# A change to a kernel

A Trainium2 kernel in raw Bass. Each change is traced through the code before it is run; then its result is given, and at the end why.

## The inputs

From the reference program:

~~~python
kernel_name = 'mk_gps_d2_gnn_r8_344d21'
~~~

The reference program's inputs, by name, type and shape:

~~~text
x: float32 [1250, 1024]
src: int32 [21250]
dst: int32 [21250]
L0_gnn_rms_w: float32 [1024]
L0_gnn_W_down: float32 [1024, 256]
L0_gnn_Wl: float32 [256, 256]
L0_gnn_Wr: float32 [256, 256]
L0_gnn_att: float32 [4, 64]
L0_gnn_W_up: float32 [256, 1024]
L0_mix_Wq: float32 [1024, 1024]
L0_mix_bq: float32 [1024]
L0_mix_Wk: float32 [1024, 1024]
L0_mix_bk: float32 [1024]
L0_mix_Wv: float32 [1024, 1024]
L0_mix_bv: float32 [1024]
L0_mix_Wo: float32 [1024, 1024]
L0_mix_bo: float32 [1024]
L0_ffn_gate_w: float32 [1024, 8]
L0_ffn_w1: float32 [8, 1024, 512]
L0_ffn_w2: float32 [8, 512, 1024]
L1_gnn_W_self0: float32 [1024, 1024]
L1_gnn_W_neigh0: float32 [1024, 1024]
L1_gnn_b0: float32 [1024]
L1_gnn_W_self1: float32 [1024, 1024]
L1_gnn_W_neigh1: float32 [1024, 1024]
L1_gnn_b1: float32 [1024]
L1_mix_w_qkv: float32 [1024, 3072]
L1_mix_w_o: float32 [1024, 1024]
L1_ffn_Wg: float32 [1024, 8]
L1_ffn_W1: float32 [8, 1024, 256]
L1_ffn_W2: float32 [8, 256, 1024]
~~~

## The kernel

This version passes the check below. Parts that the changes do not touch are left out, as marked.

~~~python
import math
import concourse.bass as bass
from concourse import mybir
from contextlib import ExitStack
F32 = mybir.dt.float32
F32R = mybir.dt.float32r
BF16 = mybir.dt.bfloat16
F16 = mybir.dt.float16
I32 = mybir.dt.int32
U32 = mybir.dt.uint32
ALU = mybir.AluOpType
ACT = mybir.ActivationFunctionType
AX = mybir.AxisListType
N = 1250
D = 1024
P = 128
R = 125
T = N // R
KD = D // P
CHUNKS = [(0, 418), (418, 416), (834, 416)]
SLAB = 256
NSLAB = D // SLAB
BANK = 512
# ... lines 24 to 26 left out
SPREAD = ((0, 112), (112, R))
LANDED = 16 * len(SPREAD)
def move_rows(eng, to, from_, sem):
    for a, b in SPREAD:
        eng.dma_start(to[a:b], from_[a:b]).then_inc(sem, 16)
class Link:
    def __init__(self, eng, sem, base=0):
        self.eng, self.sem, self.base, self.count = eng, sem, base, 0
# ... lines 35 to 39 left out
    def __init__(self, nc, name):
        self.nc, self.name, self.ctx, self.held = nc, name, ExitStack(), []
# ... lines 42 to 50 left out
    def ps(self, name, shape, dt=F32):
        return self.ctx.enter_context(self.nc.psum_tensor(f"{self.name}_{name}", shape, dt))
# ... lines 53 to 69 left out
    def __init__(self, ph, scores):
        self.hole = ph.sb("hole", [R, HOLE], F32)
        self.s_fill = ph.sem("filled")
        to = scores.rearrange("(t p s) h -> t p (s h)", p=R, s=N)
        self.left = [to[t][:, a * N:(a + 1) * N].rearrange("p (i c) -> p i c", c=HOLE)
                     for t in range(T) for a in range(HEADS)]
        self.count = LANDED * len(self.left)
# ... lines 77 to 80 left out
def norm_phase(nc, name, src, act_hi, act_lo, ident, dst=None, rms=None, normalize=True, load=None, counts=None):
# ... lines 82 to 90 left out
        pt = [ph.ps(f"pt{h}", [P, 2, BANK]) for h in range(2)]
        s_x = ph.sems("x_in", 2)
        s_var, s_dev, s_y = ph.sem("var"), ph.sem("dev"), ph.sem("y")
        s_tr, s_hi, s_lo = ph.sem("tr"), ph.sem("hi"), ph.sem("lo")
        s_out = ph.sems("out", 2)
        s_link, s_sq, s_rms, s_rdev = ph.sem("link"), ph.sem("sq"), ph.sem("rms"), ph.sem("rdev")
        rows = src.rearrange("(t p) c -> t p c", p=R)
# ... lines 98 to 159 left out
                def remainder(i):
                    for h in range(2):
                        dve.wait_ge(s_hi, 2 * i + h + 1)
                        for b in range(2):
                            cols = slice(4 * b, 4 * b + 4)
                            at = bass.ds(2 * R * i + R * h, R)
                            ins = dve.tensor_tensor(
                                act_lo[:, cols, at], pt[h][:, b, 0:4 * R].rearrange("p (k r) -> p k r", k=4),
                                act_hi[:, cols, at].bitcast(F32), ALU.subtract)
                        ins.then_inc(s_lo, 1)
# ... lines 170 to 234 left out
HEADS = 4
HD = HID // HEADS
EDGES = 21250
EDGE_COLS = EDGES // P
# ... lines 239 to 254 left out
def mm3(pe, out, lhs, rhs, first, last):
    pe.matmul(out, lhs[0], rhs[0], start=first, stop=False)
    pe.matmul(out, lhs[0], rhs[1], start=False, stop=False)
    return pe.matmul(out, lhs[1], rhs[0], start=False, stop=last)
class GatWeights:
    def __init__(self, ph, rms_w, w_down, wl, wr, att):
        self.sources = rms_w, w_down, wl, wr, att
        self.wd = ph.sb("wd", [P, KD, HID], F32)
        self.gain = ph.sb("gain", [P, KD], F32)
        self.wlr = ph.sb("wlr", [P, KH, 2 * HID], F32)
        self.attb = ph.sb("attb", [P, HID], F32)
        self.s_w, self.s_wlr, self.s_att = ph.sem("w"), ph.sem("wlr"), ph.sem("att")
    def load(self, sp):
        rms_w, w_down, wl, wr, att = self.sources
        sp.dma_start(self.wd[:, :, :], w_down.rearrange("(k p) n -> p k n", p=P)).then_inc(self.s_w, 16)
        sp.dma_start(self.gain[:, :], rms_w.rearrange("(k p) -> p k", p=P),
                     allow_slow_non_contiguous=True).then_inc(self.s_w, 16)
        for j, w in enumerate((wl, wr)):
            sp.dma_start(self.wlr[:, :, j * HID:(j + 1) * HID], w.rearrange("(k p) n -> p k n", p=P)).then_inc(self.s_wlr, 16)
        sp.dma_start(self.attb[:, :], att.rearrange("(o h) d -> o (h d)", o=1).to_broadcast([P, HID])).then_inc(self.s_att, 16)
# ... lines 275 to 278 left out
        wd_hi, wd_lo = (ph.sb(f"wd_{s}", [P, KD, HID], F32R) for s in ("hi", "lo"))
        wlr_hi, wlr_lo = (ph.sb(f"wlr_{s}", [P, KH, 2 * HID], F32R) for s in ("hi", "lo"))
        d_hi, d_lo = (ph.sb(f"down_{s}", [P, KH, N], F32R) for s in ("hi", "lo"))
# ... lines 282 to 285 left out
        lin_hi, lin_lo = (ph.sb(f"lin_{s}", [P, KH, 2 * HEADS], F32R) for s in ("hi", "lo"))
# ... lines 287 to 291 left out
        s_whi, s_wlo = ph.sem("whi"), ph.sem("wlo")
        s_mm, s_hi, s_lo = ph.sem("mm"), ph.sem("hi"), ph.sem("lo")
# ... lines 294 to 390 left out
    def __init__(self, ph, src, dst, att, xl, xr, scores, loops):
        self.src, self.dst, self.att, self.xl, self.xr = src, dst, att, xl, xr
        self.scores, self.loops, self.fill = scores, loops, None
        self.idx = ph.sb("idx", [P, 3, ET], I32)
        self.gl = ph.sb("gl", [P, RING, EB, ROW], F32)
        self.gr = ph.sb("gr", [P, RING, EB, ROW], F32)
        self.attb = ph.sb("attb", [P, HID], F32)
        self.e = ph.sb("e", [P, ET, HEADS], F32)
        self.s_idx, self.s_att, self.s_cell = ph.sem("idx"), ph.sem("att"), ph.sem("cell")
        self.s_e, self.s_sc = ph.sem("e"), ph.sem("sc")
        self.s_g, self.s_link = ph.sems("g", RING), ph.sem("link")
# ... lines 402 to 412 left out
    def vector(self, dve):
        idx, idf = self.idx, self.e[:, :, :].rearrange("p k h -> p (k h)")[:, 0:2 * ET].rearrange("p (j k) -> p j k", j=2)
        link = Link(dve, self.s_link)
        dve.wait_ge(self.s_idx, 2 * 16 * (2 + EB))
        dve.tensor_copy(idf[:, 0, :], idx[:, 0, :])
        link(dve.tensor_copy(idf[:, 1, :], idx[:, 1, :]))
        link(dve.scalar_tensor_tensor(idf[:, 1, :], idf[:, 1, :], float(N), idf[:, 0, :], ALU.mult, ALU.add))
        dve.tensor_copy(idx[:, 2, :], idf[:, 1, :]).then_inc(self.s_cell, 1)
        dve.wait_ge(self.s_att, 16)
        link(dve.tensor_scalar(self.attb[:, :], self.attb[:, :], 1.0 - SLOPE, None, ALU.mult))
        dve.wait_ge(self.s_cell, 1)
# ... lines 424 to 473 left out
    def __init__(self, edges, dve, first):
        self.edges, self.dve, self.u = edges, dve, first
# ... lines 476 to 495 left out
        self.src, self.dst, self.ident, self.edges, self.fill = src, dst, ident, edges, fill
        self.rows_i = ph.sb("rows_i", [PAIRS, 2, 2 * R], I32)
        self.rows = ph.sb("rows", [PAIRS, 2, 2 * R], F32)
# ... lines 499 to 508 left out
        self.before = ph.sb("before", [T, T], F32)
# ... lines 510 to 515 left out
        self.s_rows, self.s_f, self.s_tr, self.s_ends = ph.sem("rows"), ph.sem("f"), ph.sem("tr"), ph.sem("ends")
# ... lines 517 to 519 left out
    def load(self, sp):
        for j, a in enumerate((self.src, self.dst)):
            sp.dma_start(self.rows_i[:, j, :], a.rearrange("(q e) -> q e", e=2 * R)).then_inc(self.s_rows, 16)
        self.edges.sync(sp)
# ... lines 524 to 534 left out
        rows, ends, lim, span, out_of, pm = self.rows, self.ends, self.lim, self.span, self.out_of, self.pm
# ... lines 536 to 576 left out
        pm, rows, ones, span, before = self.pm, self.rows, self.ones, self.span, self.before
# ... lines 578 to 604 left out
        over = ph.sb("over", [R, 1], F32)
        s_over, s_heavy = ph.sem("over"), ph.sem("heavy")
        pa = ph.ps("pa", [R, 3, BANK])
        pt = ph.ps("pt", [R, 3, BANK])
        s_hot, s_used, s_a, s_cp = ph.sem("hot"), ph.sem("used"), ph.sem("a"), ph.sem("cp")
        s_at, s_sb, s_st, s_link = ph.sem("at"), ph.sem("sb"), ph.sem("st"), ph.sem("link")
# ... lines 611 to 711 left out
        gat = [ph.sb(f"gat_{s}", [P, KH, R], F32R) for s in ("hi", "lo")]
        raw = ph.sb("raw", [P, KH, D], F32)
        up = [ph.sb(f"up_{s}", [P, KH, D], F32R) for s in ("hi", "lo")]
        bb = ph.sb("bias", [R, D], F32)
        rows_sb = ph.sb("rows", [R, DEEP, D], F32)
        held = ph.sb("held", [R, 2, BANK], F32)
        pt = [ph.ps(f"pt{h}", [R, 3, BANK]) for h in range(2)]
        po = ph.ps("po", [R, BANK])
        pr = ph.ps("pr", [P, BANK])
        s_x, s_one = ph.sem("x"), ph.sem("one")
        s_sc, s_cnt, s_loop, s_top = ph.sems("sc", DEEP), ph.sems("cnt", DEEP), ph.sem("loop"), ph.sem("top")
        s_p, s_pt, s_w, s_o = ph.sem("p"), ph.sem("pt"), ph.sem("w"), ph.sem("o")
        s_res, s_rt, s_hi, s_lo, s_link = ph.sem("res"), ph.sem("rt"), ph.sem("hi"), ph.sem("lo"), ph.sem("link")
        s_raw, s_uhi, s_ulo, s_bias = ph.sem("raw"), ph.sem("uhi"), ph.sem("ulo"), ph.sem("bias")
        s_rows, s_biased, s_up, s_add, s_st = ph.sems("rows", DEEP), ph.sem("biased"), ph.sem("up"), ph.sem("add"), ph.sems("st", DEEP)
# ... lines 727 to 861 left out
                def rounded(t):
                    act.wait_ge(s_rt, t + 2)
                    act.activation(gat[0][:, :, :], turned, ACT.Copy).then_inc(s_hi, 1)
# ... lines 865 to 950 left out
PAIR = 2 * HD
# ... lines 952 to 958 left out
def mix_phase(nc, name, act_hi, act_lo, wq, wk, wv, biases, sum_eps, flip, ident, mixt, den_f, output, edges=None):
# ... lines 960 to 971 left out
    with Phase(nc, name) as ph:
        raw = ph.sb("raw", [P, 3 * D], F32)
        w_kv = [ph.sb(f"wkv_{s}", [P, KD, 2 * PAIR], F32R) for s in ("hi", "lo")]
        w_q = [ph.sb(f"wq_{s}", [P, KD, PAIR], F32R) for s in ("hi", "lo")]
        kv = [ph.sb(f"kv_{s}", [R, T, W3], F32R) for s in ("hi", "lo")]
        q = [ph.sb(f"q_{s}", [P, N], F32R) for s in ("hi", "lo")]
# ... lines 978 to 982 left out
        sums = [ph.sb(f"sums_{s}", [P, PAIR + MHEADS], F32R) for s in ("hi", "lo")]
# ... lines 984 to 996 left out
        s_y, s_val, s_lo, s_wlo, s_sum, s_slo = (ph.sem(x) for x in ("y", "val", "lo", "wlo", "sum", "slo"))
# ... lines 998 to 1016 left out
        at, used = {}, []
# ... lines 1018 to 1024 left out
        with nc.Block() as block:
# ... lines 1026 to 1076 left out
            def _(dve):
# ... lines 1078 to 1080 left out
                def start(g, kind, j):
                    if kind == "kv" and has_y:
                        U = unit(g, kind, j)
# ... lines 1084 to 1303 left out
class Turned:
    RINGS, HALVES = 4, 3
    def __init__(self, ph, src, act_hi, act_lo, ident, room, wide, s_room, s_done):
        self.rows, self.act_hi, self.act_lo, self.ident = src.rearrange("(t p) c -> t p c", p=R), act_hi, act_lo, ident
        self.room, self.wide, self.s_room, self.s_done = room, wide, s_room, s_done
        self.s_in = ph.sems("turn_in", self.RINGS)
        self.s_tr, self.s_hi, self.s_lo = ph.sem("turned"), ph.sem("turned_hi"), ph.sem("turned_lo")
    def tile(self, t):
        return self.room[0:R, t % self.RINGS, 0:D]
    def load(self, sp, t):
        if t >= self.RINGS:
            sp.wait_ge(self.s_tr, 2 * (t - self.RINGS) + 2)
        else:
            sp.wait_ge(self.s_room, KD)
        move_rows(sp, self.tile(t), self.rows[t], self.s_in[t % self.RINGS])
    def tensor(self, pe, t):
        pe.wait_ge(self.s_in[t % self.RINGS], LANDED * (t // self.RINGS + 1))
        for h in range(2):
            v = 2 * t + h
            if v >= self.HALVES:
                pe.wait_ge(self.s_lo, v - self.HALVES + 1)
            for k in range(4):
                at = (4 * h + k) * P
                ins = pe.transpose(self.wide[v % self.HALVES][:, k * R:(k + 1) * R], self.tile(t)[:, at:at + P],
                                   self.ident[0:R, 0:R])
            ins.then_inc(self.s_tr, 1)
# ... lines 1330 to 1337 left out
    def vector(self, dve, t):
        for h in range(2):
            v, cols = 2 * t + h, (slice(4 * h, 4 * h + 4), slice(t * R, (t + 1) * R))
            dve.wait_ge(self.s_hi, v + 1)
            dve.tensor_tensor(self.act_lo[:, cols[0], cols[1]],
                              self.wide[v % self.HALVES][:, 0:4 * R].rearrange("p (k r) -> p k r", k=4),
                              self.act_hi[:, cols[0], cols[1]].bitcast(F32), ALU.subtract).then_inc(self.s_lo, 1)
class OutputSlabs:
    def __init__(self, ph, wo, flip):
        self.wo, self.flip = wo, flip
        self.raw = ph.sb("raw", [P, 2 * D], F32)
        self.s_raw = ph.sem("raw")
    def load(self, sp, g):
        cols = slice(g * SLAB, (g + 1) * SLAB)
        if self.flip:
            to, slab = self.raw[:, :].rearrange("p (i k) -> p i k", i=2), self.wo[cols, :].rearrange("(i p) k -> p i k", p=P)
        else:
            to, slab = self.raw[:, :].rearrange("p (k n) -> p k n", n=SLAB), self.wo[:, cols].rearrange("(k p) n -> p k n", p=P)
        sp.dma_start(to, slab).then_inc(self.s_raw, 16)
def output_phase(nc, name, act_hi, act_lo, mixt, den_f, output, ident, resid, dst, edges=None, turn=None, load=None):
# ... lines 1358 to 1361 left out
    with Phase(nc, name) as ph:
        part = ph.sb("part", [P, DEEP, N], F32)
        z_f = ph.sb("z_f", [MHEADS, N], F32)
        z = [ph.sb(f"z_{s}", [MHEADS, N], F32R) for s in ("hi", "lo")]
        head_f = ph.sb("head_f", [MHEADS, D], F32)
        head = ph.sb("head", [MHEADS, D], F32R)
        w = [[ph.sb(f"w{h}_{s}", [P, KD, SLAB], F32R) for s in ("hi", "lo")] for h in range(2)]
# ... lines 1369 to 1374 left out
        s_z, s_zhi, s_zlo = ph.sem("z"), ph.sem("zhi"), ph.sem("zlo")
        s_w, s_whi, s_wlo = ph.sem("w"), ph.sem("whi"), ph.sem("wlo")
        s_res, s_mm, s_out, s_st = ph.sems("res", 2), ph.sem("mm"), ph.sem("out"), ph.sems("st", 2)
# ... lines 1378 to 1389 left out
        with nc.Block() as block:
            @block.sync
            def _(sp):
# ... lines 1393 to 1398 left out
                def rows(g):
                    cols = slice(g * SLAB, (g + 1) * SLAB)
# ... lines 1401 to 1409 left out
                for g in range(NSLAB):
# ... lines 1411 to 1418 left out
                    cols = slice(g * SLAB, (g + 1) * SLAB)
# ... lines 1420 to 1442 left out
            def _(dve):
                def split(g, c):
                    dve.wait_ge(s_whi, WC * g + c + 1)
                    whole, (hi, lo) = chunk(c, g % 2)
                    dve.tensor_tensor(lo, whole, hi.bitcast(F32), ALU.subtract).then_inc(s_wlo, 1)
# ... lines 1448 to 1498 left out
            def _(act):
                def split(g, c):
                    if flip:
                        act.wait_ge(s_w, WC * g + c + 1)
                    else:
                        act.wait_ge(s_raw, 16 * (g + 1))
                        if g >= 2:
                            act.wait_ge(s_mm, T * (g - 1))
                    whole, (hi, lo) = chunk(c, g % 2)
                    act.activation(hi, whole, ACT.Copy).then_inc(s_whi, 1)
# ... lines 1509 to 1523 left out
            def _(pe):
                def transpose(g, c):
# ... lines 1526 to 1532 left out
                    for k in range(4):
                        at = i * D + (4 * half + k) * P
# ... lines 1535 to 1594 left out
CAPR = CAP0 // LIST
# ... lines 1596 to 1616 left out
def gate_steps(ph, nc, ident):
# ... lines 1618 to 1623 left out
    ps = ph.ps("gates", [R, T, 2 * E_N])
# ... lines 1625 to 1674 left out
    def vector(dve):
        dve.wait_ge(s_under, 2)
        dve.tensor_copy(under[:, :], under_f[:, :]).then_inc(s_tri, 1)
# ... lines 1678 to 1680 left out
    def tensor(pe, out, mask):
        ins = pe.matmul(out[:, :, :], under[:, :], mask[:, :, :], start=True, stop=False)
        for t in range(T - 1):
            ins = pe.matmul(out[:, t + 1:, :], ones[:, :], mask[:, t, :].unsqueeze(1).to_broadcast([R, T - 1 - t, E_N]),
                            start=False, stop=t == T - 2)
        return ins
# ... lines 1687 to 1764 left out
        ins = pe.transpose(pt[:, t // 4, (t % 4) * R:(t % 4 + 1) * R], x[:, t, :], ident[0:R, 0:R])
# ... lines 1766 to 1769 left out
        ins = dve.tensor_copy(out[:, 4 * b * R:4 * b * R + n], pt[:, b, 0:n])
    return ins
class ExpertWeights:
    def __init__(self, ph, w1, w2):
        self.raw = ph.sb("raw", [P, 2, KD * H0], F32)
        self.s_raw = ph.sems("raw", 2)
        self.from_ = [lambda e: w1[e].rearrange("(k p) h -> p k h", p=P), lambda e: w2[e].rearrange("(k p) d -> p k d", p=P)]
        self.wide = (H0, D)
    def load(self, sp, e, j):
        sp.dma_start(self.raw[:, j, :].rearrange("p (k n) -> p k n", n=self.wide[j]), self.from_[j](e)).then_inc(self.s_raw[j], 16)
# ... lines 1780 to 1782 left out
        picked, before, p_pool, p_tensor, p_vector = pick_steps(ph, nc, prob, s_prob, CAP0)
# ... lines 1784 to 1867 left out
def expert_phase(nc, y, chosen, share, weights, ident, dst):
    with Phase(nc, "expert") as ph:
        rows = ph.sb("rows", [CAPR, 2, LIST, D], F32)
        x = [ph.sb(f"x_{s}", [P, KD, CAP0], F32R) for s in ("hi", "lo")]
        hid_f = ph.sb("hid_f", [P, 2, CAP0], F32)
        hid = [ph.sb(f"hid_{s}", [P, KH0, CAP0], F32R) for s in ("hi", "lo")]
        raw, s_raw = weights.raw, weights.s_raw
        a = [ph.sb(f"w1_{s}", [P, KD, H0], F32R) for s in ("hi", "lo")]
        b = [ph.sb(f"w2_{s}", [P, KH0, D], F32R) for s in ("hi", "lo")]
# ... lines 1877 to 1879 left out
        s_rows = ph.sems("rows", 2)
        s_ahi, s_alo, s_bhi, s_blo = ph.sem("ahi"), ph.sem("alo"), ph.sem("bhi"), ph.sem("blo")
        s_tr, s_xhi, s_xlo = ph.sem("tr"), ph.sem("xhi"), ph.sem("xlo")
        s_h, s_gelu, s_hhi, s_hlo = ph.sem("h"), ph.sem("gelu"), ph.sem("hhi"), ph.sem("hlo")
        s_o, s_out, s_add, s_turn = ph.sem("o"), ph.sem("out"), ph.sem("add"), ph.sem("turn")
# ... lines 1885 to 1887 left out
        with nc.Block() as block:
# ... lines 1889 to 1917 left out
            def _(dve):
                def split(e):
                    dve.wait_ge(s_ahi, e + 1)
                    dve.tensor_tensor(a[1][:, :, :].rearrange("p k h -> p (k h)"), raw[:, 0, :],
                                      a[0][:, :, :].rearrange("p k h -> p (k h)").bitcast(F32), ALU.subtract) \
                       .then_inc(s_alo, 1)
                def remainder(e, k):
                    dve.wait_ge(s_xhi, KD * e + k + 1)
                    dve.tensor_tensor(x[1][:, k, :], px[k % 4][:, 0:CAP0], x[0][:, k, :].bitcast(F32),
                                      ALU.subtract).then_inc(s_xlo, 1)
# ... lines 1928 to 1948 left out
                dve.sem_inc(s_out, NO)
# ... lines 1950 to 1956 left out
            def _(act):
                def split(e):
                    act.wait_ge(s_raw[0], 16 * e + 16)
                    act.activation(a[0][:, :, :].rearrange("p k h -> p (k h)"), raw[:, 0, :], ACT.Copy).then_inc(s_ahi, 1)
                def rounded(e, k):
                    act.wait_ge(s_tr, KD * e + k + 1)
                    act.activation(x[0][:, k, :], px[k % 4][:, 0:CAP0], ACT.Copy).then_inc(s_xhi, 1)
                def expert(e, last=False):
                    act.wait_ge(s_raw[1], 16 * e + 16)
                    act.activation(b[0][:, :, :].rearrange("p k d -> p (k d)"), raw[:, 1, :], ACT.Copy).then_inc(s_bhi, 1)
                    for m in range(KH0):
# ... lines 1968 to 1972 left out
                        act.activation(hid[0][:, m, :], hid_f[:, m % 2, :], ACT.Copy).then_inc(s_hhi, 1)
# ... lines 1974 to 1988 left out
            def _(pe):
                def transpose(e, h, turn, k):
# ... lines 1991 to 1997 left out
                    ins.then_inc(s_tr, 1)
                def expert(e, h, turn, last=False):
                    pe.wait_ge(s_xlo, KD * (e + 1))
                    pe.wait_ge(s_alo, e + 1)
                    for m in range(KH0):
                        cols = slice(m * P, (m + 1) * P)
# ... lines 2004 to 2007 left out
                    for i, (j, c) in enumerate(OUTS):
# ... lines 2009 to 2016 left out
                        if i < 4:
                            pe.wait_ge(s_out, NO * (e + 1))
                        else:
                            pe.wait_ge(s_out, NO * (e + 1) + i - 3)
                        toks, cols = slice(j * CAPR, (j + 1) * CAPR), slice(c * BANK, (c + 1) * BANK)
                        for k in range(KH0):
                            ins = mm3(pe, po[i % 4][0:CAPR, :], [v[:, k, toks] for v in hid], [w[:, k, cols] for w in b],
# ... lines 2024 to 2029 left out
                        expert(2 * i + h, h, i + 1 + h)
                expert(E_N - 2, 0, E_N // 2)
# ... lines 2032 to 2040 stand in the diff
        self.half = ph.sb("half", [R, 1], F32)
        self.rstd = ph.sb("rstd", [R, 1], F32)
        self.s_x, self.s_link, self.s_y = ph.sems("x_in", self.XS), ph.sem("norm_link"), ph.sem("y")
        self.s_var, self.s_dev = ph.sem("var"), ph.sem("dev")
        self.s_tr, self.s_hi, self.s_lo = ph.sem("turned"), ph.sem("turned_hi"), ph.sem("turned_lo")
        self.s_out = ph.sems("y_out", self.YS)
# ... lines 2047 to 2053 stand in the diff
    def first_half(self, dve, t):
        dve.wait_ge(self.s_x[t % self.XS], LANDED * (t // self.XS + 1))
        dve.bn_stats(self.stats[:, 0, :], self.x[t % self.XS][:, 0:BANK])
    def vector(self, dve, t):
        x, mv, var, half, rstd = self.x[t % self.XS], self.mv, self.var, self.half, self.rstd
        link = Link(dve, self.s_link, 6 * t)
        link(dve.bn_stats(self.stats[:, 1, :], x[:, BANK:D]))
# ... lines 2061 to 2063 left out
        link(dve.reciprocal(rstd[:, :], half[:, :]))
        link(dve.scalar_tensor_tensor(var[:, :], rstd[:, :], -0.5, var[:, :], ALU.mult, ALU.mult))
        link(dve.tensor_tensor(var[:, :], var[:, :], rstd[:, :], ALU.mult))
# ... lines 2067 to 2073 stand in the diff
        act.activation(self.half[:, :], self.var[:, :], ACT.Sqrt).then_inc(self.s_dev, 1)
    def tensor(self, pe, t):
        pe.wait_ge(self.s_y, t + 1)
        for h in range(2):
            v = 2 * t + h
            if v >= len(self.pt):
                pe.wait_ge(self.s_lo, v - len(self.pt) + 1)
            for k in range(4):
                cols = slice((4 * h + k) * P, (4 * h + k + 1) * P)
                ins = pe.transpose(self.pt[v % len(self.pt)][:, k * R:(k + 1) * R], self.y[t % self.YS][:, cols],
                                   self.ident[0:R, 0:R])
            ins.then_inc(self.s_tr, 1)
    def turned(self, v):
        return self.pt[v % len(self.pt)][:, 0:4 * R].rearrange("p (k r) -> p k r", k=4)
    def rounded(self, act, t):
        for h in range(2):
            act.wait_ge(self.s_tr, 2 * t + h + 1)
            act.activation(self.act_hi[:, 4 * h:4 * h + 4, t * R:(t + 1) * R], self.turned(2 * t + h), ACT.Copy) \
               .then_inc(self.s_hi, 1)
    def remainder(self, dve, t):
        for h in range(2):
            dve.wait_ge(self.s_hi, 2 * t + h + 1)
            dve.tensor_tensor(self.act_lo[:, 4 * h:4 * h + 4, t * R:(t + 1) * R], self.turned(2 * t + h),
                              self.act_hi[:, 4 * h:4 * h + 4, t * R:(t + 1) * R].bitcast(F32), ALU.subtract) \
               .then_inc(self.s_lo, 1)
    def finish(self, sp):
        for i in range(self.YS):
            sp.wait_ge(self.s_out[i], LANDED * (T // self.YS))
class SageSlabs:
    def __init__(self, ph, name, raw, w_neigh, w_self):
        self.raw, self.both = raw, (w_neigh, w_self)
        self.s_raw = ph.sem(name)
# ... lines 2106 to 2115 stand in the diff
        z = [ph.sb(f"z_{s}", [R, T, SLAB], F32R) for s in ("hi", "lo")]
        add = ph.sb("add", [R, 2, SLAB], F32)
        bb = ph.sb("bias", [R, D], F32)
# ... lines 2119 to 2131 stand in the diff
        s_part, s_tot, s_out, s_st = ph.sem("part"), ph.sem("tot"), ph.sem("out"), ph.sems("st", 2)
        s_whole, s_low, s_round = ph.sem("whole"), ph.sem("low"), ph.sem("round")
        tiles = NSLAB * T
        END = tiles - T
        norm = None
# ... lines 2137 to 2143 stand in the diff
            return out[:, u % 2, :]
        def is_heavy(eng):
            return eng.value_load(heavy[0:1, 0:1], min_val=0, max_val=1)
        def store(sp, u):
            g, t = u // T, u % T
            sp.wait_ge(s_out, u + 1)
            move_rows(sp, dst[t * R:(t + 1) * R, g * SLAB:(g + 1) * SLAB], result(u), s_st[u % 2])
        with nc.Block() as block:
            @block.sync
            def _(sp):
# ... lines 2154 to 2164 stand in the diff
                    with sp.If(more == 1):
                        if u:
                            sp.wait_ge(s_low, 2 * u)
                        move_rows(sp, whole, at[t], s_whole)
                    rows, cols = slice(t * R, (t + 1) * R), slice(g * SLAB, (g + 1) * SLAB)
# ... lines 2170 to 2179 left out
                    if norm is not None and u == END:
                        for h in range(2):
                            sp.wait_ge(s_st[h], LANDED * END // 2)
                        sp.wait_ge(s_wlo, 2 * NSLAB)
                        for i in range(2):
                            norm.load(sp, i)
                        sp.wait_ge(s_zm, tiles)
                        for i in range(2, Normed.XS):
                            norm.load(sp, i)
                    if norm is not None and u >= END + 2:
                        norm.store(sp, t - 2)
                        if t + Normed.XS - 2 < T:
                            sp.wait_ge(s_st[u % 2], LANDED * (u // 2))
# ... lines 2193 to 2198 left out
                for h in range(2):
                    sp.wait_ge(s_st[h], LANDED * tiles // 2)
            @block.gpsimd
            def _(pool):
                if resid is not None:
                    pool.wait_ge(s_bias, LANDED)
                    for u in range(tiles):
                        g = u // T
                        pool.wait_ge(s_add[u % 2], LANDED * (u // 2 + 1))
                        pool.tensor_tensor(add[:, u % 2, :], add[:, u % 2, :], bb[:, g * SLAB:(g + 1) * SLAB], ALU.add) \
                            .then_inc(s_sum, 1)
            @block.vector
            def _(dve):
                def split(s):
# ... lines 2213 to 2229 stand in the diff
                            split(2 * g + 2)
                        with dve.If(beyond == 1):
                            dve.wait_ge(s_low, 2 * u + 1)
                            dve.tensor_tensor(low[:, :, :], whole[:, :, :], low[:, :, :].bitcast(F32), ALU.subtract) \
                               .then_inc(s_low, 1)
                        if norm is not None and g == NSLAB - 1:
                            norm.first_half(dve, t)
                        dve.wait_ge(s_own, u + 1)
                        if resid is not None:
# ... lines 2239 to 2242 left out
                        dve.tensor_tensor(own[:, u % 2, :], pown[u % 2][:, 0:SLAB], more, ALU.add).then_inc(s_part, 1)
                        dve.wait_ge(s_part, u + 1)
                        dve.wait_ge(s_agg, u + 1)
                        if u >= 2 and not (norm is not None and g == NSLAB - 1):
                            dve.wait_ge(s_st[u % 2], LANDED * (u // 2))
# ... lines 2248 to 2250 left out
                        if resid is None:
                            dve.wait_ge(s_tot, u + 1)
                            dve.tensor_scalar(out[:, u % 2, :], own[:, u % 2, :], 0.0, None, ALU.max).then_inc(s_out, 1)
                        else:
                            dve.wait_ge(s_tot, u + 1)
                            dve.sem_inc(s_out, 1)
# ... lines 2257 to 2265 left out
            def _(act):
                def split(s):
                    act.wait_ge(s_raw, 16 * (s + 1))
                    act.activation(w[s % 2][0][:, :, :], raw[:, :, :], ACT.Copy).then_inc(s_whi, 1)
                def remainders(g, first, end):
                    with act.If(more == 1):
                        if g == 0 and first == 0:
                            act.wait_ge(s_cnt, LANDED * T)
                            act.activation(cnt[:, :, :, :], cnt[:, :, :, :].bitcast(F32), ACT.Copy).then_inc(s_round, 1)
                        for t in range(first, end):
                            u = T * g + t
                            act.wait_ge(s_whole, LANDED * u + LANDED)
# ... lines 2278 to 2292 stand in the diff
                            norm.deviation(act, t)
                            if t:
                                norm.rounded(act, t - 1)
                        norm.rounded(act, T - 1)
                        continue
                    remainders(g, 0, T // 2)
                    if g + 1 < NSLAB:
                        split(2 * g + 2)
                    remainders(g, T // 2, T)
                    if g + 1 < NSLAB:
                        act.wait_ge(s_own, T * (g + 1))
                        split(2 * g + 3)
# ... lines 2305 to 2322 stand in the diff
                        with pe.If(more == 1):
                            pe.wait_ge(s_round, 1)
                    for t in range(T):
# ... lines 2326 to 2328 left out
                        rows = slice(t * R, (t + 1) * R)
# ... lines 2330 to 2333 left out
                        if not t:
                            pe.wait_ge(s_zlo, T * (g + 1))
# ... lines 2336 to 2350 left out
def assign_phase(nc, act_hi, act_lo, gate_w, ident, slots, plan):
    with Phase(nc, "assign") as ph:
        prob, s_prob, pt, g_sync, g_scalar, g_tensor, g_vector = gate_steps(ph, nc, ident)
# ... lines 2354 to 2365 left out
        before = ph.sb("before", [E_N, E_N], F32)
# ... lines 2367 to 2376 left out
        ps = ph.ps("ps", [R, BANK])
        pe_of = ph.ps("pe_of", [1, BANK])
        s_tr, s_link, s_hot = (ph.sem(x) for x in ("tr", "link", "hot"))
# ... lines 2380 to 2474 left out
def block_phase(nc, y, x, slots, plan, w1, w2, ident, dst):
    DEEP = 4
    with Phase(nc, "block") as ph:
        now = ph.sb("now", [P, BLOCKS, 2], F32)
        rows = ph.sb("rows", [P, DEEP, D], F32)
        keep = ph.sb("keep", [P, DEEP, D], F32)
        out = ph.sb("out", [P, 2, D], F32)
        t_ = [ph.sb(f"t_{s}", [P, 2, KD, P], F32R) for s in ("hi", "lo")]
        act_f = ph.sb("act_f", [P, 2, H1], F32)
        hid = [ph.sb(f"hid_{s}", [P, 2, KH1, P], F32R) for s in ("hi", "lo")]
        raw = ph.sb("raw", [P, 2, 2, KD * H1], F32)
        w = [ph.sb(f"w_{s}", [P, 2, 2, KD * H1], F32R) for s in ("hi", "lo")]
# ... lines 2487 to 2491 left out
        s_raw, s_whi, s_wlo = ph.sems("raw", 2), ph.sems("whi", 2), ph.sems("wlo", 2)
        s_zero = ph.sem("zero")
        s_tr, s_thi, s_tlo = ph.sem("tr"), ph.sem("thi"), ph.sem("tlo")
        s_h, s_gelu, s_ht, s_hhi, s_hlo = ph.sem("h"), ph.sem("gelu"), ph.sem("ht"), ph.sem("hhi"), ph.sem("hlo")
        s_o, s_out, s_st = ph.sem("o"), ph.sem("out"), ph.sems("st", 2)
# ... lines 2497 to 2500 left out
        with nc.Block() as block:
            @block.sync
            def _(sp):
                sp.dma_start(now[:, :, :], slots.rearrange("(b p) c -> p b c", p=P)).then_inc(s_now, 16)
                def load(n, so_far):
                    e = sp.value_load(plan[0:1, 0, n:n + 1], min_val=0, max_val=E_N - 1)
                    slot = sp.value_load(plan[0:1, 3, n:n + 1], min_val=0, max_val=1)
                    for j, (m, width) in enumerate(((w1, H1), (w2, D))):
                        sp.wait_ge(s_raw[j], 16 * so_far)
                        sp.wait_ge(s_wlo[j], so_far)
                        sp.dma_start(raw[:, bass.ds(slot, 1), j, :].rearrange("p s (k n) -> p (s k) n", n=width),
                                     m[bass.ds(e, 1)].rearrange("e (k p) n -> p (e k) n", p=P)).then_inc(s_raw[j], 16)
# ... lines 2513 to 2588 left out
            def _(dve):
                plans = {}
                def weights(n, j):
# ... lines 2592 to 2595 left out
                    with dve.If(other == 1):
                        dve.wait_ge(s_whi[j], so_far)
                        lo, whole, hi = (v[:, slot, j, :].rearrange("p s n -> p (s n)") for v in (w[1], raw, w[0]))
# ... lines 2599 to 2611 left out
                for n in range(BLOCKS):
# ... lines 2613 to 2626 left out
                    for c in range(2):
                        cols = slice(c * BANK, (c + 1) * BANK)
# ... lines 2629 to 2632 left out
            def _(pe):
# ... lines 2634 to 2648 left out
                def hidden(n):
# ... lines 2650 to 2661 left out
                for n in range(BLOCKS):
# ... lines 2663 to 2675 left out
                    if n >= 2:
                        pe.wait_ge(s_out, n - 1)
# ... lines 2678 to 2682 left out
def gps_kernel(nc, x, src, dst, rms_w, w_down, wl, wr, att, w_up, wq, bq, wk, bk, wv, bv, wo, bo,
# ... lines 2684 to 2687 left out
    scores, at = dram("scores", (N * N, HEADS)), dram("at", (T, R, T, R))
    xl, xr = dram("xl", (N, ROW)), dram("xr", (N, ROW))
    mixt = [dram(f"mixt{i}", (D, N)) for i in range(2)]
    xs = [dram(f"x{i}", (N, D)) for i in range(2)]
    y = [dram(f"y{i}", (N, D)) for i in range(2)]
    hidden, resid, part = (dram(x, (N, D)) for x in ("hidden", "resid", "part"))
    slots = dram("slots", (BLOCKS * P, 2))
    with Phase(nc, "all") as keep:
        ident = keep.sb("ident", [P, P], F32)
        deg_inv = keep.sb("deg_inv", [R, T], F32)
        heavy = keep.sb("heavy", [1, 1], I32)
        plan = keep.sb("plan", [1, 4, BLOCKS], I32)
        def activations(ph):
            return [ph.sb(f"act_{s}", [P, KD, N], F32R) for s in ("hi", "lo")]
        with Phase(nc, "ffn0") as ffn0:
# ... lines 2703 to 2724 left out
            gat_phase(nc, scores, at, xl, ident, w_up, bo, part, xs[0])
            weights = ExpertWeights(ffn0, w1_0, w2_0)
            with Phase(nc, "gate0") as layer:
                act = activations(layer)
                norm_phase(nc, "norm1", xs[0], *act, ident, dst=y[0])
                choose_phase(nc, *act, gate0_w, ident, chosen, share, weights)
            expert_phase(nc, y[0], chosen, share, weights, ident, xs[0])
        with Phase(nc, "layer1") as layer:
# ... lines 2733 to 2740 stand in the diff
                mix_phase(nc, "mix1", *act, w_qkv[:, 0:D], w_qkv[:, D:2 * D], w_qkv[:, 2 * D:3 * D], None, 0.0, False,
# ... lines 2742 to 2748 stand in the diff
        'L0_mix_Wq', 'L0_mix_bq', 'L0_mix_Wk', 'L0_mix_bk', 'L0_mix_Wv', 'L0_mix_bv', 'L0_mix_Wo', 'L0_mix_bo',
        'L0_ffn_gate_w', 'L0_ffn_w1', 'L0_ffn_w2', 'L1_gnn_W_self0', 'L1_gnn_W_neigh0', 'L1_gnn_b0',
        'L1_gnn_W_self1', 'L1_gnn_W_neigh1', 'L1_gnn_b1', 'L1_mix_w_qkv', 'L1_mix_w_o',
# ... lines 2752 to 2771 left out
~~~

## The check

Each version is built for the chip and then run in the instruction-level simulator with its race detector on. The run must end, and the outputs must be finite and agree with the reference within bounds. A version can fail by a data race, a semaphore race, a deadlock, NaN or inf, wrong values, a read of memory that it has not written, or a refusal by the build. The simulator fills memory that was never written with NaN and refuses most reads of bytes that still belong to an earlier tile.

## Change 1, to the kernel above

~~~diff
--- before.py
+++ after.py
@@ -2032,9 +2032,9 @@
                 expert(E_N - 1, 1, None, last=True)
 class Normed:
     XS, YS = 4, 2
-    def __init__(self, ph, x, y, pt, src, dst, act_hi, act_lo, ident):
-        self.x, self.y, self.pt, self.act_hi, self.act_lo, self.ident = x, y, pt, act_hi, act_lo, ident
-        self.src, self.dst = (a.rearrange("(t p) c -> t p c", p=R) for a in (src, dst))
+    def __init__(self, ph, x, y, pt, src, dst, act_hi, act_lo, ident, cols):
+        self.x, self.y, self.pt, self.act_hi, self.act_lo, self.ident, self.cols = x, y, pt, act_hi, act_lo, ident, cols
+        self.src, self.dst = (a.rearrange("(t p) c -> t p c", p=R) if a is not None else None for a in (src, dst))
         self.stats = ph.sb("stats", [R, 2, 6], F32)
         self.mv = ph.sb("mv", [R, 2], F32)
         self.var = ph.sb("var", [R, 1], F32)
@@ -2047,7 +2047,7 @@
     def load(self, sp, t):
         if t >= self.XS:
             sp.wait_ge(self.s_y, t - self.XS + 1)
-        move_rows(sp, self.x[t % self.XS][:, 0:D - SLAB], self.src[t][:, 0:D - SLAB], self.s_x[t % self.XS])
+        move_rows(sp, self.x[t % self.XS][:, 0:self.cols], self.src[t][:, 0:self.cols], self.s_x[t % self.XS])
     def store(self, sp, t):
         sp.wait_ge(self.s_y, t + 1)
         move_rows(sp, self.dst[t], self.y[t % self.YS], self.s_out[t % self.YS])
@@ -2067,7 +2067,8 @@
         link(dve.scalar_tensor_tensor(rstd[:, :], var[:, :], 1.5, rstd[:, :], ALU.add, ALU.mult))
         if t >= self.YS:
             dve.wait_ge(self.s_tr, 2 * (t - self.YS) + 2)
-            dve.wait_ge(self.s_out[t % self.YS], LANDED * (t // self.YS))
+            if self.dst is not None:
+                dve.wait_ge(self.s_out[t % self.YS], LANDED * (t // self.YS))
         dve.tensor_scalar(self.y[t % self.YS], x, mv[:, 0:1], rstd[:, 0:1], ALU.subtract, ALU.mult).then_inc(self.s_y, 1)
     def deviation(self, act, t):
         act.wait_ge(self.s_var, t + 1)
@@ -2106,10 +2107,14 @@
     def load(self, sp, s=0):
         cols = slice(s // 2 * SLAB, (s // 2 + 1) * SLAB)
         sp.dma_start(self.raw[:, :, :], self.both[s % 2][:, cols].rearrange("(k p) n -> p k n", p=P)).then_inc(self.s_raw, 16)
-def sage_phase(nc, name, act_hi, act_lo, at, deg_inv, heavy, slabs, bias, resid, dst, ident=None, normed=None):
+def sage_phase(nc, name, act_hi, act_lo, at, deg_inv, heavy, slabs, bias, resid, dst, ident, fresh=None, normed=None):
     with Phase(nc, name) as ph:
         cnt = ph.sb("cnt", [R, T, T, R], F32R)
         raw, s_raw = slabs.raw, slabs.s_raw
+        with ExitStack() as early:
+            if fresh is not None:
+                fresh_x = early.enter_context(nc.sbuf_tensor(f"{name}_fresh_x", [R, Normed.XS, D], F32))
+                fresh_y = early.enter_context(nc.sbuf_tensor(f"{name}_fresh_y", [R, Normed.YS, D], F32))
         w_self = [ph.sb(f"ws_{s}", [P, KD, SLAB], F32R) for s in ("hi", "lo")]
         whole = ph.sb("whole", [R, T, R], F32)
         low = ph.sb("low", [R, T, R], F32R)
@@ -2119,13 +2124,14 @@
         own = ph.sb("own", [R, 2, SLAB], F32)
         out = ph.sb("out", [R, 2, SLAB], F32)
         with ExitStack() as early:
-            w_neigh = [early.enter_context(nc.sbuf_tensor(f"{name}_wn_{s}", [P, KD, SLAB], F32R)) for s in ("hi", "lo")]
+            room = early if normed is not None else ph.ctx
+            w_neigh = [room.enter_context(nc.sbuf_tensor(f"{name}_wn_{s}", [P, KD, SLAB], F32R)) for s in ("hi", "lo")]
         over = ph.sb("over", [R, 4, D], F32) if normed is not None else None
         w = [w_neigh, w_self]
         wide_pz = [ph.ps(f"pz{i}", [P, BANK]) for i in range(4)]
         pz = [x[0:R, :] for x in wide_pz]
-        pown = [ph.ps(f"pown{i}", [R, BANK]) for i in range(2)]
-        pagg = [ph.ps(f"pagg{i}", [R, BANK]) for i in range(2)]
+        wide_late = [ph.ps(f"{x}{i}", [P, BANK]) for x in ("pown", "pagg") for i in range(2)]
+        pown, pagg = ([x[0:R, :] for x in wide_late[i:i + 2]] for i in (0, 2))
         s_cnt, s_bias, s_whi, s_wlo = ph.sem("cnt"), ph.sem("bias"), ph.sem("whi"), ph.sem("wlo")
         s_zm, s_zhi, s_zlo = ph.sem("zm"), ph.sem("zhi"), ph.sem("zlo")
         s_add, s_sum, s_own, s_agg = ph.sems("add", 2), ph.sem("sum"), ph.sem("own"), ph.sem("agg")
@@ -2137,7 +2143,12 @@
         if normed is not None:
             whole_rows = raw[0:R, :, :].rearrange("p k n -> p (k n)")
             xs = [whole_rows[:, i * D:(i + 1) * D] for i in range(2)] + [over[:, i, :] for i in range(2)]
-            norm = Normed(ph, xs, [over[:, 2 + i, :] for i in range(2)], wide_pz, dst, normed, act_hi, act_lo, ident)
+            norm = Normed(ph, xs, [over[:, 2 + i, :] for i in range(2)], wide_pz, dst, normed, act_hi, act_lo, ident,
+                          D - SLAB)
+        new = None
+        if fresh is not None:
+            new = Normed(ph, [fresh_x[:, i, :] for i in range(Normed.XS)], [fresh_y[:, i, :] for i in range(Normed.YS)],
+                         wide_late, fresh, None, act_hi, act_lo, ident, D)
         def result(u):
             if norm is not None and u >= END:
                 return norm.x[(u - END) % Normed.XS][:, D - SLAB:D]
@@ -2154,11 +2165,21 @@
                 def slab(s):
                     sp.wait_ge(s_wlo, s)
                     slabs.load(sp, s)
+                if new is not None:
+                    for t in range(2):
+                        new.load(sp, t)
+                    slabs.load(sp)
+                    for t in range(2, Normed.XS):
+                        new.load(sp, t)
                 move_rows(sp, bb, bias.rearrange("(o n) -> o n", o=1).to_broadcast([R, D]), s_bias)
                 for k in range(T):
                     move_rows(sp, cnt[:, k, :, :].bitcast(F32), at[k], s_cnt)
                     if k == 2:
                         slab(1)
+                    if new is not None and k + Normed.XS < T:
+                        new.load(sp, k + Normed.XS)
+                if new is not None:
+                    sp.wait_ge(new.s_tr, 2 * T)
                 more = is_heavy(sp)
                 for u in range(tiles):
                     g, t = u // T, u % T
@@ -2213,17 +2234,32 @@
                     dve.wait_ge(s_whi, s + 1)
                     dve.tensor_tensor(w[s % 2][1][:, :, :], raw[:, :, :], w[s % 2][0][:, :, :].bitcast(F32), ALU.subtract) \
                        .then_inc(s_wlo, 1)
-                split(0)
+                def z_rest(u):
+                    dve.wait_ge(s_zhi, u + 1)
+                    dve.tensor_tensor(z[1][:, u % T, :], pz[u % 4][:, 0:SLAB], z[0][:, u % T, :].bitcast(F32), ALU.subtract) \
+                       .then_inc(s_zlo, 1)
+                if new is not None:
+                    for t in range(T + 2):
+                        if t < T:
+                            new.first_half(dve, t)
+                            new.vector(dve, t)
+                        if t == 0:
+                            split(0)
+                        if 1 <= t <= T:
+                            new.remainder(dve, t - 1)
+                        if t >= 2:
+                            z_rest(t - 2)
+                    split(1)
+                else:
+                    split(0)
                 dve.wait_ge(s_bias, LANDED)
                 beyond = is_heavy(dve)
                 for g in range(NSLAB):
-                    for t in range(T):
+                    for t in range(T if g or new is None else 0):
                         u = T * g + t
                         if u == T // 2:
                             split(1)
-                        dve.wait_ge(s_zhi, u + 1)
-                        dve.tensor_tensor(z[1][:, t, :], pz[u % 4][:, 0:SLAB], z[0][:, t, :].bitcast(F32), ALU.subtract) \
-                           .then_inc(s_zlo, 1)
+                        z_rest(u)
                     for t in range(T):
                         u = T * g + t
                         if t == 5 and g + 1 < NSLAB:
@@ -2278,15 +2314,30 @@
                             if u:
                                 act.wait_ge(s_agg, u)
                             act.activation(low[:, :, :], whole[:, :, :], ACT.Copy).then_inc(s_low, 1)
-                split(0)
+                def z_round(u):
+                    act.wait_ge(s_zm, u + 1)
+                    act.activation(z[0][:, u % T, :], pz[u % 4][:, 0:SLAB], ACT.Copy).then_inc(s_zhi, 1)
+                if new is not None:
+                    for t in range(T + 2):
+                        if t < T:
+                            new.deviation(act, t)
+                        if t == 0:
+                            split(0)
+                        if 1 <= t <= T:
+                            new.rounded(act, t - 1)
+                        if t >= 2:
+                            z_round(t - 2)
+                    act.wait_ge(new.s_y, T)
+                    split(1)
+                else:
+                    split(0)
                 more = is_heavy(act)
                 for g in range(NSLAB):
-                    for t in range(T):
+                    for t in range(T if g or new is None else 0):
                         u = T * g + t
                         if u == T // 2:
                             split(1)
-                        act.wait_ge(s_zm, u + 1)
-                        act.activation(z[0][:, t, :], pz[u % 4][:, 0:SLAB], ACT.Copy).then_inc(s_zhi, 1)
+                        z_round(u)
                     if norm is not None and g == NSLAB - 1:
                         for t in range(T):
                             remainders(g, t, t + 1)
@@ -2305,18 +2356,28 @@
                         act.wait_ge(s_agg, T * (g + 1))
             @block.tensor
             def _(pe):
+                def z_product(u):
+                    if u >= 4:
+                        pe.wait_ge(s_zlo, u - 3)
+                    rows = slice(u % T * R, (u % T + 1) * R)
+                    for k in range(KD):
+                        ins = mm3(pe, pz[u % 4][:, 0:SLAB], (act_hi[:, k, rows], act_lo[:, k, rows]),
+                                  [x[:, k, :] for x in w[0]], k == 0, k == KD - 1)
+                    ins.then_inc(s_zm, 1)
+                if new is not None:
+                    for t in range(T + 1):
+                        if t < T:
+                            new.tensor(pe, t)
+                        if t == 0:
+                            pe.wait_ge(s_wlo, 1)
+                        else:
+                            pe.wait_ge(new.s_lo, 2 * t)
+                            z_product(t - 1)
                 more = is_heavy(pe)
                 for g in range(NSLAB):
                     pe.wait_ge(s_wlo, 2 * g + 1)
-                    for t in range(T):
-                        u = T * g + t
-                        if u >= 4:
-                            pe.wait_ge(s_zlo, u - 3)
-                        rows = slice(t * R, (t + 1) * R)
-                        for k in range(KD):
-                            ins = mm3(pe, pz[u % 4][:, 0:SLAB], (act_hi[:, k, rows], act_lo[:, k, rows]),
-                                      [x[:, k, :] for x in w[0]], k == 0, k == KD - 1)
-                        ins.then_inc(s_zm, 1)
+                    for t in range(T if g or new is None else 0):
+                        z_product(T * g + t)
                     pe.wait_ge(s_wlo, 2 * g + 2)
                     if not g:
                         pe.wait_ge(s_cnt, LANDED * T)
@@ -2733,8 +2794,7 @@
             act = activations(layer)
             slab = layer.sb("slab", [P, KD, SLAB], F32)
             slabs = [SageSlabs(layer, f"slabs{i}", slab, *w) for i, w in enumerate(((w_neigh0, w_self0), (w_neigh1, w_self1)))]
-            norm_phase(nc, "norm2", xs[0], *act, ident, load=slabs[0].load)
-            sage_phase(nc, "sage0", *act, at, deg_inv, heavy, slabs[0], b0, None, hidden)
+            sage_phase(nc, "sage0", *act, at, deg_inv, heavy, slabs[0], b0, None, hidden, ident, fresh=xs[0])
             with Phase(nc, "sums1") as sums:
                 den_f = sums.sb("den_f", [MHEADS, N], F32)
                 output = OutputSlabs(sums, w_o, False)
@@ -2742,7 +2802,7 @@
                           ident, mixt[1], den_f, output)
                 output_phase(nc, "out1", *act, mixt[1], den_f, output, ident, xs[0], resid,
                              turn=hidden, load=slabs[1].load)
-            sage_phase(nc, "sage1", *act, at, deg_inv, heavy, slabs[1], b1, resid, xs[1], ident, y[1])
+            sage_phase(nc, "sage1", *act, at, deg_inv, heavy, slabs[1], b1, resid, xs[1], ident, normed=y[1])
             assign_phase(nc, *act, gate1_w, ident, slots, plan)
         block_phase(nc, y[1], xs[1], slots, plan, w1_1, w2_1, ident, out)
 _INS = ['x', 'src', 'dst', 'L0_gnn_rms_w', 'L0_gnn_W_down', 'L0_gnn_Wl', 'L0_gnn_Wr', 'L0_gnn_att', 'L0_gnn_W_up',
~~~

### Trace

1. The hunks, in order.
- `Normed.__init__`, `load`, `vector`: takes `cols`; `dst` may be None; the load width is `0:self.cols`; the `s_out` wait is skipped when `dst` is None.
- `sage_phase` signature and space: `fresh_x` [125,4,1024] and `fresh_y` [125,2,1024] are allocated and released before `w_self`; `w_neigh` stays held if `normed` is None; `pown`/`pagg` become [128,BANK] tensors viewed at `0:R`.
- `Normed` construction: sage1 passes `D - SLAB`; `new` reads xs[0], uses `wide_late` as `pt`, and takes width D.
- sync: loads of x, slab 0, more loads inside the `cnt` loop, then a wait on `s_tr`.
- vector, scalar, tensor: `z_rest`, `z_round`, `z_product` are factored out, with a pipelined prologue for slab 0 and T zero trips at g=0.
- caller: `norm_phase("norm2")` is removed, `fresh=xs[0]` is added, and sage1 names `normed=y[1]`.

2. Aliasing in SBUF. After release, the next tensors start where `fresh_x` starts. `fresh_x` is 4*4096 = 16384 bytes and `fresh_y` 8192, ending at 24576. `w_self` hi and lo are 8192 each, exactly over `fresh_x`. `whole` (5000 bytes) covers 16384 to 21384 and `low` runs to about 26400. `z` therefore starts past `fresh_y`, and so do `bb`, `own`, `out` and `w_neigh`. This matters because `z`, `bb` and `w_neigh` are written during the prologue. Only `w_self`, `whole` and `low` share bytes with the normalisation.

3. Can `w_self` be written while x is still live? Its first writer is scalar `split(1)`, behind `act.wait_ge(new.s_y, T)`. The tenth `s_y` comes from the tensor_scalar that is the last reader of x tile 9; earlier readers precede it on the Vector FIFO. The x loads were each waited for in `first_half`. Vector `split(1)` follows all its own x reads and waits `s_whi` 2. That closes the overlap.

4. Can `whole` land on a live y? It is loaded by sync only after `sp.wait_ge(new.s_tr, 2 * T)`, i.e. 20, which the last transposes of tile 9 give. Transposes are the only readers of y, since `new.store` is never called. `low` is written by ScalarE after `s_whole`, hence after that same point. No live byte is hit.

5. Space in sage0 is close to the limit: act 80000, slab 8192, cnt 50000, w_self 16384, whole and low 10000, z 20480, add/own/out 6144, bb 4096, w_neigh 16384 make 211680, against about 212992 usable. `Normed` adds 48+8+4+4+4 = 68, and ident, deg_inv, heavy and plan come on top. BLOCKS is not printed. However, sage1 in the passing version holds the same list, with `over` (16384) in place of `w_neigh` (16384) and the same `Normed` scalars, inside the same `layer`. The new sage0 peak equals that peak, so it fits.

6. `w_neigh` must not be under `stats` or `mv`: `room = early if normed is not None else ph.ctx` keeps it held in sage0. In sage1 `over` still lies on it as before.

7. PSUM: four `pz` plus four `wide_late` are 8 banks, as before. Transposes write [128,125] at columns up to 500 of a 512-column bank, and 128 partitions need the widened tensors. Does PE write `pown` while prologue readers remain? Before `z_product(9)` PE passes `pe.wait_ge(new.s_lo, 2 * t)` with t=10, so all 20 remainders, and the ScalarE reads before them, have finished.

8. Bank reuse inside the prologue: v=4 reuses bank 0 after `s_lo` 1, and v=19 waits `s_lo` 16. In `pz`, u=4 waits `s_zlo` 1. ScalarE reads first and Vector second through `s_hi` and `s_zhi`. PE never starts a bank before Vector's increment. The same-bank collision of two engines that the Trainium skill's PSUM page warns of is excluded by these waits.

9. Deadlock, first trips. Sync issues x0, x1, slab 0, x2, x3, bias, cnt[0]. `load(4)` waits `s_y` 1, which needs only x0 and ScalarE `deviation(0)`. ScalarE then splits slab 0 (`s_raw` 16), and Vector `split(0)` gives `s_wlo` 1. At k=2 `slab(1)` waits `s_wlo` 1, reached at Vector t=0. PE runs `tensor(0)` on `s_y` 1, then waits `s_wlo` 1. At t=1 Vector makes y1 before `remainder(0)`; PE does `tensor(1)`, waits `s_lo` 2, then `z_product(0)`.

10. A middle trip, t=5. Vector tensor_scalar waits `s_tr` 8, given by PE `tensor(3)`. `remainder(4)` needs `tensor(4)`, whose v=8,9 wait `s_lo` 5 and 6, given by Vector at t=3. `z_rest(3)` needs `z_product(3)`, which waits `s_lo` 8 (`remainder(3)`, Vector t=4). ScalarE has the same order: deviation(5), rounded(4), z_round(3). x load 9 waits `s_y` 6 at k=5, before Vector needs it. No cycle.

11. Last trips. t=10: `remainder(9)` and `z_rest(8)`; PE t=10 runs `z_product(9)`, which waits `s_zlo` 6. t=11: `z_rest(9)`. Counts at the end are `s_zm` = `s_zhi` = `s_zlo` = 10, just what g=1 continues from (u=10 waits `s_zlo` 7). The main loop at g=0 waits `s_zlo` 10 on PE, which is met.

12. Is `split(1)` run twice or never? With `new`, g=0 has zero trips, and u starts at 10 afterwards, so `u == T // 2` never fires; the explicit calls run once. In sage1 the old path is intact. PE's `s_wlo` 2 wait is met after ScalarE passes `s_raw` 32.

13. Scratch on Vector: successive tiles now run close together. Does `first_half(t+1)` overwrite `stats[0]` under the aggregation of tile t? That consumer lies before the linked reciprocal and multiplies, which have been waited for. `mv` and `rstd` of tile t are read by the final tensor_scalar, while the next write of `mv` follows a waited `bn_stats` later on the FIFO. `half` is rewritten only after `s_var` t+2. Lines 2061 to 2063 are not printed, but the block is the one sage1 uses, with base `6 * t`.

14. y reuse: tile t waits `s_tr` 2(t-2)+2. With `dst` None no DMA reads y, so dropping the `s_out` wait loses nothing and prevents a wait on increments that never come.

15. Data: `new.load` covers all 1024 columns and act_hi/act_lo columns 0 to 1249 are filled. PE reads rows of tile t only after `s_lo` 2t+2. `slabs.load(sp)` supplies the slab 0 that `norm_phase` used to load. In sage1 `cols` is 768, as before, with the last 256 coming from `result`. The removed y was never stored, so no reader is lost.

16. Weighing: no fault was found. The riskiest access is `w_self` over `fresh_x`, closed by `act.wait_ge(new.s_y, T)`; next is `whole` over `fresh_y`, closed by the `s_tr` wait. Residual doubt lies in unprinted lines. The version is expected to pass.

Verdict before the run: it passes the check (chance of passing: 88 in 100).

### Result

The version passed the check. It also gave the right result on a Trainium2 chip.

## Why change 1 passed

A near version failed with a data race:

~~~text
RaceCondition: Single-core race (core 0)
WRITE(sage0_wn_hi) without proper synchronization with prior op READ(sage0_var) which is DVE instruction #2129, but this WRITE is only synchronized with DVE instructions through #2125.
Prior Instruction I-17221 : DVE TensorScalarPtr wait:S[sage0_norm_link]>=5 out=[dt.float32@sage0_rstd_set:[[1, 125], [1, 1]]] in=[dt.float32@sage0_var_set:[[1, 125], [1, 1]], 1.5, dt.float32@sage0_rstd_set:[[1, 125], [1, 1]]] op0=AluOpType.add reverse0=False op1=AluOpType.mult reverse1=False apply_transpose=False is_tensor_scalar_addr=False is_scalar_tensor_tensor=True is_tensor_tensor_scan=False negate_second_output=False  update:S[sage0_norm_link]++1
[cut]
~~~

From that version to this one:

~~~diff
--- before.py
+++ after.py
@@ -2125,5 +2125,6 @@
         out = ph.sb("out", [R, 2, SLAB], F32)
         with ExitStack() as early:
-            w_neigh = [early.enter_context(nc.sbuf_tensor(f"{name}_wn_{s}", [P, KD, SLAB], F32R)) for s in ("hi", "lo")]
+            room = early if normed is not None else ph.ctx
+            w_neigh = [room.enter_context(nc.sbuf_tensor(f"{name}_wn_{s}", [P, KD, SLAB], F32R)) for s in ("hi", "lo")]
         over = ph.sb("over", [R, 4, D], F32) if normed is not None else None
         w = [w_neigh, w_self]
~~~

The easiest break is where the small tiles of `Normed` land. `stats`, `mv`, `var`, `half` and `rstd` are allocated after `w_neigh`. In sage1, `over` (16384 bytes) fills exactly the space `w_neigh` (2 x 8192) gave back, so they land beyond it. In sage0 `over` is None. If `w_neigh` were released there too, they would lie on its first bytes.

The line `room = early if normed is not None else ph.ctx` keeps `w_neigh` held in sage0, while `new` normalises and slab 0 is split at the same time.

The near version lacks it, and the message names exactly that pair: WRITE(sage0_wn_hi) against READ(sage0_var), DVE instruction #2129, the `rstd` step that waits `norm_link` 5. The write is ordered only through #2125. Its writer is not printed; likely it is ScalarE's `split(0)`, issued after `new.deviation(act, 0)`, which waits only for `s_var`, while Vector still has to read `var`.

The deciding rule, from the message and the code: tensors that share bytes within one phase need a wait or an explicit drain covering the last reader on a compute engine before the bytes are written again. The deliberate overlaps have one: `act.wait_ge(new.s_y, T)` before `w_self` replaces x, and `sp.wait_ge(new.s_tr, 2 * T)` before `whole` replaces y.

The trace in hindsight. The forecast was right. Step 6 decided it: it asked whether `w_neigh` lies under `stats` or `mv` and quoted the line that holds it, the same line the near version lacks. It did not follow which write would hit which read. Steps 3 and 4 close the other two overlaps; their counts, `s_y` 10 and `s_tr` 20, hold on recount. The sum 211680 and the 68 bytes of step 5 also hold.



Step 13 rested on left-out lines of the statistics chain; the build and the run settle that for this version, and the chip result was also right.

To carry over. When a phase gains an optional part that allocates scratch after an early-released buffer, check for each combination of options which tensor takes the released bytes, and whether a wait orders its last reader before the old buffer's next write.
